# A change to a kernel

A Trainium2 kernel in raw Bass. Each change is traced through the code before it is run; then its result is given, and at the end why.

## The inputs

From the reference program:

~~~python
kernel_name = 'mk_prb_d1_jaxref_r8_18a394'
~~~

The reference program's inputs, by name, type and shape:

~~~text
L0_attn_x: float32 [8, 512, 128]
L0_attn_c_attn_w: float32 [384, 128]
L0_attn_c_attn_b: float32 [384]
L0_attn_q2l_w: float32 [32, 8]
L0_attn_q2l_b: float32 [32]
L0_attn_kv2l_w: float32 [32, 8]
L0_attn_kv2l_b: float32 [32]
L0_attn_l2o_w: float32 [8, 32]
L0_attn_l2o_b: float32 [8]
L0_attn_wqk_w: float32 [32, 32]
L0_attn_wqk_b: float32 [32]
L0_attn_cproj_w: float32 [128, 128]
L0_attn_cproj_b: float32 [128]
L0_ffn_router_w: float32 [7, 128]
L0_ffn_routing_bias: float32 [7]
L0_ffn_sw1: float32 [352, 128]
L0_ffn_sw2: float32 [128, 352]
L0_ffn_sw3: float32 [352, 128]
L0_ffn_ew1: float32 [7, 352, 128]
L0_ffn_ew2: float32 [7, 128, 352]
L0_ffn_ew3: float32 [7, 352, 128]
~~~

## The kernel

This version passes the check below. Parts that the changes do not touch are left out, as marked.

~~~python
import numpy as np
import concourse.bass as bass
from concourse import mybir
from contextlib import ExitStack
F32 = mybir.dt.float32
F32R = mybir.dt.float32r
BF16 = mybir.dt.bfloat16
I32 = mybir.dt.int32
U32 = mybir.dt.uint32
ALU = mybir.AluOpType
ACT = mybir.ActivationFunctionType
AX = mybir.AxisListType
B, T, C = 8, 512, 128
H = 16
HD = C // H
L = 32
I = 352
E = 7
P = 128
N = B * T
NT = N // P
HG = P // L
G_PER_PAIR = H // HG
PAIRS = B // 2
PT = 2 * T
QT = T // P
STEPS = PAIRS * H
GROUPS = STEPS // HG
SLOTS = 5
SBANKS = 3
KROWS = 3 * L
SROWS = KROWS + 2
VW = HD + 1
# ... lines 34 to 36 left out
IC = [P, P, I - 2 * P]
TC = 512
TT = TC // P
CHUNKS = N // TC
CW = C + 2
YRING = 4
ETILES = NT + E - 1
ETABLE = ETILES + 2
MASKED = -3.0e38
SCALE = float(L) ** -0.5
FIRST, LAST = -3, STEPS + 4
# ... lines 48 to 50 left out
TENSOR_ORDER = ('SSTSTTTSSTSTSTST', 'SSSTTTSTSTTSSSTT')
# ... lines 52 to 60 left out
XW = ETABLE // XL
KH, KL, QH, QL = range(4)
XRING = 4
ORDER = list(range(XRING, CHUNKS)) + list(range(XRING))
def columns(**widths):
    at, out = 0, {}
# ... lines 67 to 74 left out
LATE, LATE_W = columns(cosr=T, sinr=T, mask=T, wqk=P, wqk_b=1, lat_b=4)
def packed(table, width, **parts):
    out = np.zeros((P, width), np.float32)
    for name, where in table.items():
        part = np.asarray(parts[name], np.float32)
        out[:, where] = part.reshape(P, -1)
    return out
def key_tile(b, slot):
    return slot if b == 0 else QT - 1 - slot
def prob_at(b, j):
    return (j if b == 0 else QT - 1 - j), (0 if 2 * PW[j] < PCOLS else PCOLS - PW[j])
def shape_constants():
# ... lines 87 to 91 left out
    mask = np.zeros((P, T), np.float32)
# ... lines 93 to 96 left out
    return {
# ... lines 98 to 101 left out
        "cosr": np.tile(cos, (HG, 1)).astype(np.float32),
        "sinr": np.tile(sin * sign, (HG, 1)).astype(np.float32),
# ... lines 104 to 109 left out
def build(nc, d, out):
    ctx = ExitStack()
    with ctx:
        def keep(name, shape, dt):
            return ctx.enter_context(nc.sbuf_tensor(name, shape, dt))
        def sem(name):
            return ctx.enter_context(nc.semaphore(name))
        def under(*parts):
            with ExitStack() as below:
                return [below.enter_context(nc.sbuf_tensor(*part)) for part in parts]
        bank = [ctx.enter_context(nc.psum_tensor(f"bank{i}", [P, 512], F32)) for i in range(8)]
        latent = nc.dram_tensor("latent", [2, 2, C, N], F32, kind="Internal").ap()
        sorted_x = nc.dram_tensor("sorted_x", [ETABLE * P, CW], F32, kind="Internal").ap()
        early = keep("early", [P, EARLY_W], F32)
        tile_expert = keep("tile_expert", [P, ETABLE], I32)
        const_row = keep("const_row", [P, C], F32)
        w13H, = under(("w13H", [C, E, 2 * I], F32R))
        dkq = keep("dkq", [P, 4, 2, PT], F32R)
        attn_stack = ExitStack()
        with attn_stack:
            def sb(name, shape, dt):
                return attn_stack.enter_context(nc.sbuf_tensor(name, shape, dt))
            late = sb("late", [P, LATE_W], F32)
            wout = sb("wout", [C, C], F32)
            wl2 = sb("wl2", [KROWS, 4, P], F32R)
            v_all = sb("v_all", [P, NT, VB, VW], F32)
            w13, w2 = under(("w13", [C, E, 2 * I], F32), ("w2", [P, E, 3, C], F32))
# ... lines 137 to 156 stand in the diff
        rstd = sb("rstd", [P, NT], F32)
        shift = sb("shift", [P, NT], F32)
        fold = sb("fold", [P, FOLD_W], F32)
        shared = sb("shared", [P, SHARED_W], F32)
        wl2_raw = sb("wl2_raw", [KROWS, 4, P], F32)
# ... lines 162 to 174 left out
        hT = sb("hT", [P, 2, 3, TC], F32)
# ... lines 176 to 187 left out
        before, cnt, nt_e, end_e, off_e = (sb(name, [P, E], F32) for name in ("before", "cnt", "nt_e", "end_e",
                                                                             "off_e"))
        tot = pr
        tk1, tk2, tq1, tq2 = (dkq[:, kind, 1, :].bitcast(F32) for kind in range(4))
# ... lines 192 to 203 left out
        cosr, sinr, wqk = late[:, LATE["cosr"]], late[:, LATE["sinr"]], late[:, LATE["wqk"]]
        wqk_b, lat_b = late[:, LATE["wqk_b"]], late[:, LATE["lat_b"]]
# ... lines 206 to 220 left out
        xc_high, xc_low = sem("xc_high"), sem("xc_low")
        qk_ready, qk_high, qk_low = sem("qk_ready"), sem("qk_high"), sem("qk_low")
        latent_out, stk_set = sem("latent_out"), [sem(f"stk_set{G}") for G in range(3)]
        fb_ready, fb_used = sem("fb_ready"), sem("fb_used")
        k0_added, k0_high, k0_low = sem("k0_added"), sem("k0_high"), sem("k0_low")
        q0_added, q0_ready, q0_high, q0_full, q0_low = (sem("q0_added"), sem("q0_ready"), sem("q0_high"),
                                                        sem("q0_full"), sem("q0_low"))
# ... lines 228 to 232 left out
        row_sorted = sem("row_sorted")
        VG = 3
        HALVES = (range(NT // 2, NT), range(NT // 2))
# ... lines 236 to 241 stand in the diff
        X3 = d["x"].rearrange("(t p) c -> p t c", p=P)
        with nc.Block() as block:
            @block.sync
            def _(sp):
                for s, i in enumerate(ORDER):
                    if s >= XRING:
                        sp.wait_ge(xn_ready, TT * (s - XRING + 1))
                        sp.wait_ge(stats_ready, s - XRING + 1)
                    sp.dma_start(x[:, i % XRING, :, :], X3[:, TT * i:TT * (i + 1), :]).then_inc(x_in[i], 16)
                    if s == XRING - 1:
                        sp.dma_start(shared[:], d["shared"]).then_inc(shared_in, 16)
                sp.dma_start(wl2_raw[:], d["wl2"]).then_inc(wl2_in, 16)
                sp.dma_start(late[:], d["late"]).then_inc(late_in, 16)
                def store_base(c):
                    sp.wait_ge(so_added, c + 1)
                    sp.dma_start(out[TC * c:TC * (c + 1), :].rearrange("(t p) c -> p t c", p=P),
                                 x[:, c % XRING, :, :]).then_inc(base_out[c % XRING], 16)
                def reload(c):
                    sp.wait_ge(base_out[c % XRING], 16)
                    sp.dma_start(x[:, c % XRING, :, :], X3[:, TT * c:TT * (c + 1), :]).then_inc(x_again[c % XRING], 16)
                for c in range(CHUNKS):
                    cols = slice(TC * c, TC * (c + 1))
                    sp.wait_ge(qk_high, 2 * c + 2)
                    sp.wait_ge(qk_low, 2 * c + 2)
                    if c == 2:
                        sp.wait_ge(latent_out, 64)
# ... lines 268 to 270 left out
                    if c in (2, 5):
                        G = (2, 5).index(c)
                        for r, hl in enumerate((0, 0, 1)):
                            sp.dma_start(stk[L * r:L * (r + 1), G, :, :].bitcast(F32),
                                         latent[hl, :, L * G:L * (G + 1), 0:PT].rearrange("k i n -> i k n")
                                         ).then_inc(stk_set[G], 16)
                    if c == CHUNKS - 1:
                        sp.wait_ge(fb_ready, len(PIECES))
                        for r, hl in enumerate((0, 0, 1)):
                            sp.dma_start(stk[L * r:L * (r + 1), 0, :, :].bitcast(F32),
                                         latent[hl, :, 2 * L:3 * L, 0:PT].rearrange("k i n -> i k n")
                                         ).then_inc(stk_set[2], 16)
                    if c:
# ... lines 284 to 289 stand in the diff
                for G in range(3):
                    sp.wait_ge(stk_set[G], 48)
            @block.gpsimd
            def _(pool):
# ... lines 294 to 298 left out
                for i in range(ETABLE // 4):
                    pool.dma_start(sorted_x[4 * P * i:4 * P * (i + 1), :].rearrange("(p a) c -> p a c", p=P),
# ... lines 301 to 308 left out
                def add_halves(t1, t2, f, used, added):
                    half = slice(T * f, T * (f + 1))
                    pool.wait_ge(fb_used, used)
                    nc.gpsimd.tensor_tensor(t1[:, half], t1[:, half], t2[:, half], ALU.add).then_inc(added, 1)
# ... lines 313 to 338 left out
            def _(act):
# ... lines 340 to 424 left out
            def _(pe):
# ... lines 426 to 432 left out
                def values(s):
                    for j in groups_of(s):
# ... lines 435 to 437 left out
                        for k, t in enumerate(VGROUPS[j]):
                            w = VB * HD
                            last = nc.tensor.matmul(VBK[j % 2][:, w * k:w * (k + 1)], xnT[:, P * t:P * (t + 1)], wvr,
                                                    start=True, stop=True, skip_group_check=True)
                        last.then_inc(v_ready, 1)
                def fold_heads():
                    pe.wait_ge(fold_in, 16)
                    for g in range(G_PER_PAIR):
                        last = nc.tensor.matmul(FB[:, 0:C], oproj[:, g, :], kvT[:, g, :], start=(g == 0),
                                                stop=(g == G_PER_PAIR - 1), skip_group_check=True)
                    last.then_inc(m1_ready, 1)
                def fold_bias():
                    pe.wait_ge(m1_copied, 1)
                    for g in range(G_PER_PAIR):
                        last = nc.tensor.matmul(FB[:, C:C + 1], oproj[:, g, :], kvb, start=(g == 0),
# ... lines 453 to 478 left out
                def latents(c):
                    for k in range(2):
                        if c:
                            pe.wait_ge(qk_low, 2 * (c - 1) + k + 1)
                        split_product(QB[k][:], wq1H[:, k, :], wq1L[:, k, :], xcH[:, c % 2, :], xcL[:, c % 2, :]
                                      ).then_inc(qk_ready, 1)
                def shared_hidden(c, k):
                    u = 3 * c + k
                    if u >= 2:
                        pe.wait_ge(sh_gate, u - 1)
                    for half in range(2):
                        cols = slice(half * I + P * k, half * I + P * k + IC[k])
                        last = split_product(HB[2 * (u % 2) + half][0:IC[k], :], w13sH[:, cols], w13sL[:, cols],
                                             xcH[:, c % 2, :], xcL[:, c % 2, :])
                    last.then_inc(sh_ready, 1)
                def project(c, place):
                    if (c, place) not in PROJECT:
                        return
                    n = PROJECT[c, place]
                    k, f, ab = PIECES[n]
                    if n == 0:
                        pe.wait_ge(stk_set[0], 48)
                        pe.wait_ge(wl_low, 1)
                        pe.wait_ge(pos_ready, 1)
                    else:
# ... lines 504 to 509 stand in the diff
                    if f:
                        pe.wait_ge(q0_full, f)
# ... lines 512 to 522 stand in the diff
                def prefix():
                    pe.wait_ge(onehot_ready, 1)
                    pe.wait_ge(const_copied, 1)
# ... lines 526 to 530 left out
                pe.wait_ge(xt_copied, CHUNKS)
                pe.wait_ge(v_copied, len(VGROUPS))
                for c in range(CHUNKS):
                    pe.wait_ge(xc_low, c + 1)
                    latents(c)
                    project(c, 0)
                    if c == 0:
                        pe.wait_ge(ws_low, 1)
                    shared_hidden(c, 0)
# ... lines 540 to 554 stand in the diff
                def norm_stats(s):
                    i = ORDER[s]
                    dve.wait_ge(x_in[i], 16)
                    for t in range(TT * i, TT * (i + 1)):
                        last = nc.vector.bn_stats(stats[:, t, :], x[:, i % XRING, t % TT, :])
                    last.then_inc(stats_ready, 1)
                    dve.wait_ge(stats_ready, s + 1)
                    for t in range(TT * i, TT * (i + 1)):
                        last = nc.vector.bn_aggr(mv[:, t, :], stats[:, t, :])
                    last.then_inc(mean_ready, 1)
                    dve.wait_ge(mean_ready, s + 1)
                    nc.vector.tensor_scalar(sd[:, TT * i:TT * (i + 1)], mv[:, TT * i:TT * (i + 1), 1], 1e-5, None,
                                            ALU.add).then_inc(var_ready, 1)
                def inverse(s):
# ... lines 569 to 572 left out
                    nc.vector.scalar_tensor_tensor(shift[:, cols], mv[:, cols, 0], -1.0, rstd[:, cols], ALU.mult,
                                                   ALU.mult).then_inc(rstd_ready, 1)
# ... lines 575 to 702 left out
                def latent_low(c):
                    for k in range(2):
                        dve.wait_ge(qk_high, 2 * c + k + 1)
                        nc.vector.scalar_tensor_tensor(qkL[:, k, :], QB[k][:], b1[:, k:k + 1],
                                                       qkH[:, k, :].bitcast(F32), ALU.add, ALU.subtract
                                                       ).then_inc(qk_low, 1)
                def shared_gate(c, k):
                    u = 3 * c + k
                    dve.wait_ge(sh_silu, u + 1)
                    if c >= 2:
                        dve.wait_ge(so_ready, c - 1)
                    nc.vector.tensor_tensor(hT[0:IC[k], c % 2, k, :], h1[0:IC[k], u % 2, :],
                                            HB[2 * (u % 2) + 1][0:IC[k], :], ALU.mult).then_inc(sh_gate, 1)
                def rope(c, place):
                    if (c, place) not in PROJECT:
                        return
                    n = PROJECT[c, place]
                    k, f, ab = PIECES[n]
                    half = slice(T * f, T * (f + 1))
                    if n == 0:
                        dve.wait_ge(late_in, 16)
                    dve.wait_ge(fb_ready, n + 1)
                    nc.vector.scalar_tensor_tensor(((tq1, tq2), (tk1, tk2))[k][ab][:, half], FB[:],
                                                   lat_b[:, 2 * k + ab:2 * k + ab + 1], (cosr, sinr)[ab],
                                                   ALU.add, ALU.mult).then_inc(fb_used, 1)
                def shared_add(c):
                    dve.wait_ge(so_ready, c + 1)
                    if c >= XRING:
# ... lines 731 to 739 stand in the diff
                    if c + 1 < CHUNKS:
                        low(c + 1)
                    latent_low(c)
# ... lines 743 to 748 stand in the diff
                    route(c, 2)
                    shared_gate(c, 2)
                    rope(c, 2)
# ... lines 752 to 764 stand in the diff
    yn = sb("yn", [P, 2, 2 * QT, C], F32)
    yT = sb("yT", [C, QT * P], F32)
    xres = sb("xres", [P, 2 * QT, C], F32)
    scratch = sb("scratch", [P, 2, T], BF16)
    mx = sb("mx", [P, 2, 2 * QT], F32)
    mxT = sb("mxT", [2 * QT, 2, 2, P], F32R)
    rz = sb("rz", [P, 2 * QT, 2], F32)
# ... lines 772 to 782 left out
    cosr, sinr, mask = late[:, LATE["cosr"]], late[:, LATE["sinr"]], late[:, LATE["mask"]]
    wqk, wqk_b, lat_b = late[:, LATE["wqk"]], late[:, LATE["wqk_b"]], late[:, LATE["lat_b"]]
    S = bank[0:SBANKS]
# ... lines 786 to 799 stand in the diff
    st_ready, exp_done, cut_done, pv_done = sem("st_ready"), sem("exp_done"), sem("cut_done"), sem("pv_done")
    y_copied, z_ready, rz_ready, z_used = sem("y_copied"), sem("z_ready"), sem("rz_ready"), sem("z_used")
# ... lines 802 to 812 left out
    XT, YE, GT = bank[4], bank[5], bank[6:8]
# ... lines 814 to 825 left out
    def turn_part(n):
        pair, part = (n - 20) // H, (n - 20) % H
# ... lines 828 to 836 left out
    with nc.Block() as block:
        @block.sync
        def _(sp):
            def fill(m):
                g, h, slot = m // HG, m % HG, m % SLOTS
                if h == 0 and g:
                    sp.wait_ge(kl_ready, 2 * g)
                    sp.wait_ge(qh_ready, 2 * g)
                    sp.wait_ge(ql_ready, 2 * g)
                if m >= SLOTS:
                    sp.wait_ge(st_ready, 8 * (m - SLOTS) + 8)
                rows = slice(L * h, L * (h + 1))
                for r, parts in enumerate((slice(KH, QH + 1, 2), slice(KH, QL + 1, 3), slice(KL, QH + 1))):
                    sp.dma_start(KQ[L * r:L * (r + 1), :, slot, :].bitcast(F32),
# ... lines 851 to 857 stand in the diff
                    sp.wait_ge(mxT_copied, m + 1)
                    for hl in range(2):
                        sp.dma_start(KQ[KROWS + hl:KROWS + hl + 1, 1, m % SLOTS, :].bitcast(F32),
                                     mxT[:, m % 2, hl, :].bitcast(F32)).then_inc(mx_in[m % 2], 16)
                m = n + 4
                if 0 <= m < STEPS:
                    fill(m)
            for half in range(2):
                sp.wait_ge(o_added, 2 * (PAIRS - 1) + half + 1)
                rows = slice(PT * (PAIRS - 1) + T * half, PT * (PAIRS - 1) + T * (half + 1))
                sp.dma_start(out[rows, :].rearrange("(p t) c -> p t c", t=QT),
                             xres[:, QT * half:QT * (half + 1), :]).then_inc(mixed_out, 16)
        @block.gpsimd
        def _(pool):
            def add_k(G, f):
                half = slice(T * f, T * (f + 1))
                pool.wait_ge(pa_used, 8 * (G - 1) + 2 * f + 2)
                nc.gpsimd.tensor_tensor(tk1[:, half], tk1[:, half], tk2[:, half], ALU.add).then_inc(k_added, 1)
            def add_q(G, f):
                half = slice(T * f, T * (f + 1))
                pool.wait_ge(pa_used, 8 * (G - 1) + 4 + 2 * f + 2)
                nc.gpsimd.tensor_tensor(tq1[:, half], tq1[:, half], tq2[:, half], ALU.add).then_inc(q_added, 1)
# ... lines 880 to 884 left out
            def low_q(G, f):
                half = slice(T * f, T * (f + 1))
                pool.wait_ge(qf_ready, 2 * (G - 1) + f + 1)
                nc.gpsimd.tensor_tensor(dkq[:, QL, G % 2, half], tq2[:, half], dkq[:, QH, G % 2, half].bitcast(F32),
                                        ALU.subtract).then_inc(ql_ready, 1)
            WORK = {(0, 0): (add_q, 1, 1),
# ... lines 891 to 894 left out
                    (2, 0): (add_k, 0, 1),
                    (3, -1): (add_q, 0, 0),
# ... lines 897 to 909 stand in the diff
                for slot in range(QT):
                    if 0 <= n < STEPS:
                        pool.wait_ge(exp_done, 8 * n + 2 * slot + 2)
                        step = min(PW[slot], PCOLS - PW[slot])
                        diag = prob[:, n % 4, slot, 0:2 * step].rearrange("p (b k) -> p b k", b=2)[:, :, 0:P]
                        nc.gpsimd.affine_select(out=diag, in_=diag, compare_op=ALU.is_ge, fill=0.0, base=0,
                                                pattern=[[0, 2], [1, P]], channel_multiplier=-1
                                                ).then_inc(cut_done, 1)
                    turn(n, slot)
            pool.wait_ge(mixed_out, 16 * (PAIRS + 1))
            for t in range(ETILES):
# ... lines 921 to 924 left out
                pool.indirect_dma_start(out, bass.IndirectOffsetOnAxis(token[:, t:t + 1], 0), ye[:, t % YRING, :],
                                        None, compute_op=ALU.add).then_inc(scattered[t % 2], 16)
# ... lines 927 to 929 left out
        def _(act):
            def high_k(G, f):
                half = slice(T * f, T * (f + 1))
                act.wait_ge(k_added, 2 * (G - 1) + f + 1)
                if G >= 2 and f == 0:
                    for m in range(HG * (G - 2), HG * (G - 1)):
                        act.wait_ge(filled[m % SLOTS], 48 * (m // SLOTS + 1))
                nc.scalar.copy(dkq[:, KH, G % 2, half], tk1[:, half]).then_inc(kh_ready, 1)
# ... lines 938 to 950 left out
            def high_q(G, f):
                half = slice(T * f, T * (f + 1))
                act.wait_ge(wq_ready, 2 * (G - 1) + f + 1)
                nc.scalar.activation(dkq[:, QH, G % 2, half], M[:], ACT.Identity, bias=wqk_b).then_inc(qh_ready, 1)
            def full_q(G, f):
                half = slice(T * f, T * (f + 1))
                nc.scalar.activation(tq2[:, half], M[:], ACT.Identity, bias=wqk_b).then_inc(qf_ready, 1)
# ... lines 958 to 973 left out
            def load_w13(es):
                if es.start == 0:
                    act.wait_ge(pa_ready, 8 * GROUPS - 8)
                    act.wait_ge(kl_ready, 2 * GROUPS - 2)
                    act.wait_ge(wq_ready, 2 * GROUPS - 2)
# ... lines 979 to 994 stand in the diff
                    load_latents(G + 1, part)
                if n in ROWS_AT:
                    load_rows(ROWS_AT[n])
                if n in W13_AT:
                    load_w13(slice(*W13_AT[n]))
                if n == W2_AT:
                    act.dma_start(w2[:], d["w2"]).then_inc(w2_in, 16)
                if n in (STEPS, STEPS + 2):
                    copy_xT((n - STEPS) // 2)
                if n % H == 8 and 0 <= n - H < STEPS:
                    pair = n // H - 1
                    act.wait_ge(o_added, 2 * pair + 2)
                    act.dma_start(out[PT * pair:PT * (pair + 1), :].rearrange("(f p t) c -> p f (t c)", f=2, t=QT),
# ... lines 1008 to 1013 left out
                for i in range(9):
# ... lines 1015 to 1040 left out
                    if i < 8 and 0 <= n < STEPS:
# ... lines 1042 to 1045 left out
                        cell, at = prob_at(b, j)
# ... lines 1047 to 1062 left out
        def _(pe):
# ... lines 1064 to 1069 left out
            def value_round(pair, j, first, final):
                batches, head = 2 * pair // H, 2 * pair % H
                if first:
                    if pair:
                        pe.wait_ge(y_copied, pair)
                    else:
                        pe.wait_ge(y_clear, 1)
                    pe.wait_ge(cut_done, 8 * pair + 8)
                c0 = T - PW[j]
                for b in range(2):
                    cell, at = prob_at(b, j)
                    for hp in range(2):
                        q = 2 * b + hp
                        last = nc.tensor.matmul(Y[L * q:L * q + VW, c0:T],
                                                v_all[:, 2 * QT * batches + QT * b + j, head + hp, :],
                                                prob[:, (2 * pair + hp) % 4, cell, at:at + PW[j]],
                                                start=first, stop=final, skip_group_check=True)
                if final:
                    last.then_inc(pv_done, 1)
            def project(G, part, ab):
                f = part % 2
                kd = 2 - 2 * (part // 2) + ab
# ... lines 1092 to 1102 stand in the diff
                nc.tensor.matmul(out_, wH, aL, start=False, stop=False)
                return nc.tensor.matmul(out_, wL, aH, start=False, stop=True)
            def x_transpose(t):
                if t % XW == 0:
                    pe.wait_ge(xs_in[t // XW], 16)
                if t == 0:
                    pe.wait_ge(exp_done, 8 * STEPS)
# ... lines 1110 to 1112 left out
            def expert_of(t):
                return pe.value_load(tile_expert[0:1, t:t + 1], min_val=0, max_val=E - 1)
            e_of = {}
            def hidden(t):
# ... lines 1117 to 1123 left out
                for half in range(2):
                    cols = slice(I * half, I * (half + 1))
                    last = split_product(bank[2 * (t % 2) + half][:, 0:I], xsH[:, t % 2, :], xsL[:, t % 2, :],
# ... lines 1127 to 1130 left out
            def gate_transpose(u):
# ... lines 1132 to 1134 left out
                for k in range(3):
                    last = nc.tensor.transpose(GT[u % 2][0:IC[k], P * k:P * (k + 1)],
                                               gg[:, u % 2, P * k:P * k + IC[k]], ident)
                last.then_inc(gT_ready, 1)
            def last_product(u):
# ... lines 1140 to 1144 left out
                for k in range(3):
                    last = nc.tensor.matmul(YE[:, P * (u % 2):P * (u % 2 + 1)], gT[0:IC[k], u % 2, k, :],
# ... lines 1147 to 1149 left out
            def scores(m, i):
                b = i % 2
                q = QT - 1 - key_tile(b, i // 2)
                w = max(P * (q + 1), 2 * P)
                k = 8 * m + i
                if i == 0:
                    pe.wait_ge(filled[m % SLOTS], 48 * (m // SLOTS + 1))
                if k >= SBANKS:
                    pe.wait_ge(s_max, k - SBANKS + 1)
                nc.tensor.matmul(S[k % SBANKS][:, 0:w], KQ[0:KROWS, 1, m % SLOTS, T * b + P * q:T * b + P * (q + 1)],
                                 KQ[0:KROWS, 0, m % SLOTS, T * b:T * b + w], start=True, stop=True).then_inc(s_ready, 1)
            def scores_by_key(n, i):
# ... lines 1162 to 1171 left out
                nc.tensor.matmul(ST[b][:, 0:T - q0], KQ[0:SROWS, 0, n % SLOTS, T * b + P * j:T * b + P * (j + 1)],
                                 KQ[0:SROWS, 1, n % SLOTS, T * b + q0:T * (b + 1)], start=True, stop=True
                                 ).then_inc(st_ready, 1)
            def latent_scores(G, f):
                pe.wait_ge(q_added, 2 * (G - 1) + f + 1)
# ... lines 1177 to 1185 stand in the diff
                if n == STEPS:
                    x_transpose(0)
                if n == STEPS + 2:
                    x_transpose(1)
                    hidden(0)
                kinds = TENSOR_ORDER[n % 2]
                for at in range(len(kinds) + 1):
                    m = n + 1
                    if at == MAX_T_AT[n % 2] and 0 <= m < STEPS:
                        pe.wait_ge(s_max, 8 * m + 8)
                        m_free()
                        nc.tensor.transpose(MXT, mx[:, m % 2, :], ident).then_inc(mxT_ready, 1)
                        issued["mx"] += 1
# ... lines 1199 to 1202 left out
                    if at == YT_AT[n % 2] and pair is not None:
                        m_free()
                        for t in range(QT):
                            last = nc.tensor.transpose(M[:, P * t:P * (t + 1)], yn[:, pair % 2, QT * f + t, :], ident)
                        last.then_inc(ynT_ready, 1)
# ... lines 1208 to 1212 left out
                    if (n % 2, at) == SUMS_AT and pair is not None:
                        pe.wait_ge(y_copied, pair + 1)
                        m_free()
                        Z = M[:].rearrange("p (b q c) -> p q b c", b=2, q=QT)
                        for q in range(QT):
                            last = nc.tensor.transpose(Z[:, q], ysb[:, P * q:P * (q + 1)], ident)
                        last.then_inc(z_ready, 1)
                        issued["z"] += 1
                    pair, f = out_part(n)
                    if at == OUT_AT[n % 2] and pair is not None:
                        m_free()
                        for t in range(QT):
                            last = nc.tensor.matmul(M[:, C * t:C * (t + 1)], yT[:, P * t:P * (t + 1)], wout[:],
                                                    start=True, stop=True, skip_group_check=True)
                        last.then_inc(out_ready, 1)
                        issued["o"] += 1
                    pair = values_of(n)
                    if (n % 2, at) in VALUES_AT and pair is not None:
                        for j, first, final in VALUES_AT[n % 2, at]:
# ... lines 1232 to 1238 stand in the diff
            x_transpose(2)
            pe.wait_ge(z_used, STEPS // 2)
            for half in range(2):
                for t in range(QT):
                    last = nc.tensor.transpose(bank[2 + half][:, P * t:P * (t + 1)],
                                               yn[:, (PAIRS - 1) % 2, QT * half + t, :], ident)
                last.then_inc(ynT_ready, 1)
            gate_transpose(0)
            for half in range(2):
                pe.wait_ge(ynT_copied, 2 * (PAIRS - 1) + half + 1)
                for t in range(QT):
                    last = nc.tensor.matmul((Y, M)[half][:, C * t:C * (t + 1)], (yT, ysb)[half][:, P * t:P * (t + 1)],
                                            wout[:], start=True, stop=True, skip_group_check=True)
                last.then_inc(out_ready, 1)
# ... lines 1253 to 1255 left out
            for t in range(2, ETILES + 2):
# ... lines 1257 to 1259 left out
                    x_transpose(t + 2)
                if t <= ETILES:
                    gate_transpose(t - 1)
# ... lines 1263 to 1270 stand in the diff
                t1, t2 = ((tk1, tk2), (tq1, tq2))[part // 2]
                kd = 2 - 2 * (part // 2) + ab
                if G > 1 and part // 2 == 0 and ab == 0:
                    dve.wait_ge(kl_ready, 2 * (G - 2) + f + 1)
                if G > 1 and part // 2 == 1 and ab == 0:
# ... lines 1276 to 1283 stand in the diff
                    dve.wait_ge(h_ready, t - 1)
                nc.vector.tensor_tensor(xsL[:, t % 2, :], XT[:, P * (t % 2):P * (t % 2 + 1)],
                                        xsH[:, t % 2, :].bitcast(F32), ALU.subtract).then_inc(xs_low, 1)
            def split_expert(e):
                if e == 0:
                    for m in range(STEPS - HG, STEPS):
                        dve.wait_ge(filled[m % SLOTS], 48 * (m // SLOTS + 1))
                dve.wait_ge(w13_in[W13_PART[e]], 16)
                nc.vector.tensor_copy(w13H[:, e, :], w13[:, e, :]).then_inc(w_high, 1)
                dve.wait_ge(w_high, e + 1)
# ... lines 1294 to 1302 stand in the diff
                    if (n, i) in SPLIT:
                        split_expert(SPLIT[n, i])
                    if n in (STEPS + 1, STEPS + 2) and i == 0:
                        low_xT(n - STEPS - 1)
                    m = n + 1
                    if i == MAX_LOW_AT[n % 2] and 0 <= m < STEPS:
# ... lines 1309 to 1312 left out
                    if i == OUT_ADD_AT[n % 2] and pair is not None:
# ... lines 1314 to 1316 left out
                        nc.vector.tensor_tensor(rows, rows, M[:], ALU.add).then_inc(o_added, 1)
                    for ab in range(2):
                        if i == ROPE_AT[n % 2][ab] and live(G):
                            rope(G, part, ab)
                    pair = row_sums(n)
                    if i == SUMS_USED_AT and pair is not None:
                        Z = M[:].rearrange("p (t h c) -> p t h c", t=2 * QT, h=2)
# ... lines 1324 to 1327 left out
                        if head == 0 and batches >= 2:
                            dve.wait_ge(ynT_ready, 2 * (batches - 1))
# ... lines 1330 to 1350 stand in the diff
                    dve.wait_ge(silu_done, t + 1)
                    if t >= 2:
                        dve.wait_ge(gT_ready, t - 1)
                    nc.vector.tensor_tensor(gg[:, t % 2, :], g1[:, t % 2, :], bank[2 * (t % 2) + 1][:, 0:I], ALU.mult
                                            ).then_inc(gate_done, 1)
                if t % XW == 0:
                    last = min(t + XW, ETILES)
                    rows = (xs_early[:, t:last] if t < XV * XW else xs_late[:, t - XV * XW:last - XV * XW])
                    dve.wait_ge(xs_in[t // XW], 16)
                    nc.vector.tensor_copy(token[:, t:last], rows[:, :, C + 1]).then_inc(tokens_ready, 1)
                if t + 2 < ETILES:
                    low_xT(t + 2)
                if t == 0:
                    for half in range(2):
                        dve.wait_ge(out_ready, 2 * (PAIRS - 1) + half + 1)
                        rows = xres[:, QT * half:QT * (half + 1), :].rearrange("p t c -> p (t c)")
                        nc.vector.tensor_tensor(rows, rows, (Y, M)[half][:], ALU.add).then_inc(o_added, 1)
# ... lines 1368 to 1389 left out
def kernel(L0_attn_x, L0_attn_c_attn_w, L0_attn_c_attn_b, L0_attn_q2l_w, L0_attn_q2l_b, L0_attn_kv2l_w,
# ... lines 1391 to 1400 left out
    kinds = np.stack([block_diagonal(w.T, HG) for w in (q2l, q2l[swap], kv2l, kv2l[swap])], axis=1)
# ... lines 1402 to 1413 left out
    arrays = {
# ... lines 1415 to 1424 left out
        "late": packed(LATE, LATE_W, cosr=k["cosr"], sinr=k["sinr"], mask=k["mask"],
                       wqk=block_diagonal(wqk.T, HG), wqk_b=np.tile(a(L0_attn_wqk_b), HG),
                       lat_b=np.stack([np.tile(z, HG) for z in (q2lb, q2lb[swap], kv2lb, kv2lb[swap])], axis=1)),
        "wl2": np.tile(kinds, (3, 1, 1)),
# ... lines 1429 to 1440 left out
~~~

## The check

Each version is built for the chip and then run in the instruction-level simulator with its race detector on. The run must end, and the outputs must be finite and agree with the reference within bounds. A version can fail by a data race, a semaphore race, a deadlock, NaN or inf, wrong values, a read of memory that it has not written, or a refusal by the build. The simulator fills memory that was never written with NaN and refuses most reads of bytes that still belong to an earlier tile. The race detector takes semaphore waits and drains, with what follows from them, as order. Queue order serves between TensorE's matmuls and transposes, except in the row-tile case below; on another engine it does not order a compute instruction's write after an earlier compute instruction's read, whatever the distance. It also counts as data races, when nothing orders them, two engines on one PSUM bank and 32-partition quadrant, reads included; two matmuls from different row tiles of one tiling mode into one bank and quadrant; and two Pool instructions in which different Q7 cores both read or both write the same 16 partitions, the cores being counted from each operand's start partition. A wait on an engine's compute instruction covers its earlier compute instructions. Most reads of SBUF or PSUM bytes last written under another tensor's name are refused, padding included.

## Change 1, to the kernel above

~~~diff
--- before.py
+++ after.py
@@ -137,20 +137,25 @@
             w13L, = under(("w13L", [C, E, 2 * I], F32R))
             stk = sb("stk", [KROWS, 2, 2, PT], F32R)
             turns = [sb(name, [P, PT], F32) for name in ("tk1", "tk2", "tq1", "tq2")]
+            KQ_first, = under(("KQ_first", [P, 2, SLOTS, PT], F32R))
+            filled = [sem(f"filled{i}") for i in range(SLOTS)]
+            pa_ready, pa_used = sem("pa_ready"), sem("pa_used")
+            shared_state = (KQ_first, turns, filled, pa_ready, pa_used)
             base_out = [sem(f"base_out{i}") for i in range(XRING)]
             prologue(nc, d, bank, sem, early, tile_expert, const_row, wout, wl2, v_all, late, stk, dkq, latent, sorted_x, out,
-                     base_out)
+                     base_out, shared_state)
             attention(nc, d, bank, sem, sb, early, late, wout, wl2, v_all, stk, turns, dkq, (w13, w13H, w13L, w2),
-                      latent, tile_expert, const_row, sorted_x, out, under, base_out)
+                      latent, tile_expert, const_row, sorted_x, out, under, base_out, shared_state)
 def prologue(nc, d, bank, sem, early, tile_expert, const_row, wout, wl2, v_all, late, stk, dkq, latent, sorted_x, out,
-             base_out):
+             base_out, shared_state):
+    KQ_first, turns, filled, pa_ready, pa_used = shared_state
     tmp = ExitStack()
     with tmp:
         def sb(name, shape, dt):
             return tmp.enter_context(nc.sbuf_tensor(name, shape, dt))
         x = sb("x", [P, XRING, TT, C], F32)
+        xnT = sb("xnT", [C, N], F32)
         xn = sb("xn", [P, NT, CW], F32)
-        xnT = sb("xnT", [C, N], F32)
         stats = sb("stats", [P, NT, 6], F32)
         mv = sb("mv", [P, NT, 2], F32)
         sd = sb("sd", [P, NT], F32)
@@ -236,6 +241,8 @@
         VGROUPS = [list(ts[k:k + VG]) for ts in HALVES for k in range(0, len(ts), VG)]
         def groups_of(s):
             return [j for j, ts in enumerate(VGROUPS) if ts[-1] // TT == ORDER[s]]
+        def shared_bank(c):
+            return SY if c < CHUNKS - 1 else HB[0]
         PIECES = [(k, f, ab) for k in (1, 0) for f in range(2) for ab in range(2)]
         PROJECT = {(3, 2): 0, (4, 1): 1, (4, 2): 2, (5, 1): 3, (5, 2): 4, (6, 0): 5, (6, 1): 6, (6, 2): 7}
         XT, VBK, HB, QB, SY, FB = bank[0:2], bank[2:4], bank[0:4], bank[4:6], bank[6], bank[7]
@@ -284,6 +291,16 @@
                         store_base(c - 1)
                     if 2 <= c < 2 + XRING:
                         reload(c - 2 + XRING)
+                sp.wait_ge(xc_high, CHUNKS)
+                sp.wait_ge(xc_low, CHUNKS)
+                for i in range(2):
+                    sp.wait_ge(base_out[i], 32)
+                sp.wait_ge(k0_low, 2)
+                sp.wait_ge(q0_high, 2)
+                sp.wait_ge(q0_low, 2)
+                for r, parts in enumerate((slice(KH, QH + 1, 2), slice(KH, QL + 1, 3), slice(KL, QH + 1))):
+                    sp.dma_start(KQ_first[L * r:L * (r + 1), :, 0, :].bitcast(F32),
+                                 dkq[0:L, parts, 0, :].bitcast(F32)).then_inc(filled[0], 16)
                 store_base(CHUNKS - 1)
                 sp.wait_ge(latent_out, 32 * CHUNKS)
                 sp.wait_ge(late_in, 16)
@@ -504,6 +521,16 @@
                         pe.wait_ge(fb_used, n)
                     nc.tensor.matmul(FB[:], wl2[:, 2 * k + ab, :], stk[:, 0, k, T * f:T * (f + 1)], start=True, stop=True
                                      ).then_inc(fb_ready, 1)
+                def project_next(n):
+                    part, ab = n // 2, n % 2
+                    k, f = 1 - part // 2, part % 2
+                    if n == 0:
+                        pe.wait_ge(stk_set[1], 48)
+                        pe.wait_ge(qk_low, 2 * CHUNKS)
+                    if n >= 2:
+                        pe.wait_ge(pa_used, n - 1)
+                    nc.tensor.matmul(QB[n % 2][:], wl2[:, 2 * k + ab, :], stk[:, 1, k, T * f:T * (f + 1)], start=True,
+                                     stop=True).then_inc(pa_ready, 1)
                 def query_product(f):
                     pe.wait_ge(q0_added, f + 1)
                     pe.wait_ge(fb_used, len(PIECES))
@@ -512,11 +539,11 @@
                     nc.tensor.matmul(FB[:], wqk, tq1[:, T * f:T * (f + 1)], start=True, stop=True).then_inc(q0_ready, 1)
                 def shared_out(c):
                     pe.wait_ge(sh_gate, 3 * c + 3)
-                    if c:
+                    if 0 < c < CHUNKS - 1:
                         pe.wait_ge(so_added, c)
                     for t in range(TT):
                         for k in range(3):
-                            last = nc.tensor.matmul(SY[:, C * t:C * (t + 1)], hT[0:IC[k], c % 2, k, P * t:P * (t + 1)],
+                            last = nc.tensor.matmul(shared_bank(c)[:, C * t:C * (t + 1)], hT[0:IC[k], c % 2, k, P * t:P * (t + 1)],
                                                     w2s[0:IC[k], k, :], start=(k == 0), stop=(k == 2),
                                                     skip_group_check=True)
                     last.then_inc(so_ready, 1)
@@ -540,15 +567,25 @@
                     if c == 1:
                         prefix()
                     project(c, 1)
+                    if c == CHUNKS - 1:
+                        break
                     shared_hidden(c, 1)
                     shared_hidden(c, 2)
                     project(c, 2)
-                    if c == 7:
-                        query_product(1)
                     if c:
                         shared_out(c - 1)
-                    if c == 6:
+                    if c == CHUNKS - 2:
                         query_product(0)
+                project_next(0)
+                shared_hidden(CHUNKS - 1, 1)
+                project_next(1)
+                query_product(1)
+                shared_out(CHUNKS - 2)
+                project_next(2)
+                project_next(3)
+                shared_hidden(CHUNKS - 1, 2)
+                for n in range(4, 8):
+                    project_next(n)
                 shared_out(CHUNKS - 1)
             @block.vector
             def _(dve):
@@ -731,9 +768,16 @@
                         dve.wait_ge(x_again[c % XRING], 16)
                     for t in range(TT * c, TT * (c + 1)):
                         row = x[:, c % XRING, t % TT, :]
-                        last = nc.vector.scalar_tensor_tensor(row, SY[:, C * (t % TT):C * (t % TT + 1)],
+                        last = nc.vector.scalar_tensor_tensor(row, shared_bank(c)[:, C * (t % TT):C * (t % TT + 1)],
                                                               w_shared[:, t:t + 1], row, ALU.mult, ALU.add)
                     last.then_inc(so_added, 1)
+                def rope_next(n):
+                    part, ab = n // 2, n % 2
+                    half = slice(T * (part % 2), T * (part % 2 + 1))
+                    kd = 2 - 2 * (part // 2) + ab
+                    dve.wait_ge(pa_ready, n + 1)
+                    nc.vector.scalar_tensor_tensor(turns[n // 4 * 2 + ab][:, half], QB[n % 2][:], lat_b[:, kd:kd + 1],
+                                                   (cosr, sinr)[ab], ALU.add, ALU.mult).then_inc(pa_used, 1)
                 low(0)
                 clip_logits()
                 for c in range(CHUNKS):
@@ -743,6 +787,8 @@
                     rope(c, 0)
                     route(c, 0)
                     shared_gate(c, 0)
+                    if c == CHUNKS - 1:
+                        break
                     rope(c, 1)
                     route(c, 1)
                     shared_gate(c, 1)
@@ -752,13 +798,23 @@
                     route(c, 3)
                     if c:
                         shared_add(c - 1)
+                rope_next(0)
+                shared_gate(CHUNKS - 1, 1)
+                rope_next(1)
+                shared_add(CHUNKS - 2)
+                rope_next(2)
+                rope_next(3)
+                shared_gate(CHUNKS - 1, 2)
+                for n in range(4, 8):
+                    rope_next(n)
                 shared_add(CHUNKS - 1)
 def attention(nc, d, bank, sem, sb, early, late, wout, wl2, v_all, stk, turns, dkq, expert_weights, latent, tile_expert,
-              const_row, sorted_x, out, under, base_out):
+              const_row, sorted_x, out, under, base_out, shared_state):
     _, g1 = under(("before_g1", [P, (SLOTS - 1) * PT], F32), ("g1", [P, 2, I], F32))
     _, gg = under(("before_gg", [P, (2 * SLOTS - 1) * PT], F32), ("gg", [P, 2, I], F32))
-    KQ = sb("KQ", [P, 2, SLOTS, PT], F32R)
-    tk1, tk2, tq1, tq2 = turns
+    KQ = shared_state[0]
+    sb("KQ_room", [P, 2, SLOTS, PT], F32R)
+    _, (tk1, tk2, tq1, tq2), filled, pa_ready, pa_used = shared_state
     w13, w13H, w13L, w2 = expert_weights
     prob = sb("prob", [P, 4, QT, PCOLS], F32)
     ysb = sb("ysb", [P, T], F32)
@@ -786,14 +842,10 @@
     ST = bank[SBANKS:SBANKS + 2]
     Y, PA, M = bank[5], bank[6], bank[7]
     MXT = M[0:2 * QT, 0:P]
-    def projected(G, part, ab):
-        return PA if G > 1 else (PA, ST[0], ST[1])[(2 * part + ab) % 3]
     y_clear, minus_set, ones_set = sem("y_clear"), sem("minus_set"), sem("ones_set")
     stk_in = [sem(f"stk_in{i}") for i in range(2)]
-    pa_ready, pa_used = sem("pa_ready"), sem("pa_used")
     k_added, q_added, kh_ready, kl_ready = sem("k_added"), sem("q_added"), sem("kh_ready"), sem("kl_ready")
     wq_ready, qh_ready, qf_ready, ql_ready = sem("wq_ready"), sem("qh_ready"), sem("qf_ready"), sem("ql_ready")
-    filled = [sem(f"filled{i}") for i in range(SLOTS)]
     mx_in = [sem(f"mx_in{i}") for i in range(2)]
     s_ready, s_max = sem("s_ready"), sem("s_max")
     mxT_ready, mxT_high, mxT_copied = sem("mxT_ready"), sem("mxT_high"), sem("mxT_copied")
@@ -851,7 +903,6 @@
                                  dkq[rows, parts, g % 2, :].bitcast(F32)).then_inc(filled[slot], 16)
             for i in range(XRING):
                 sp.wait_ge(base_out[i], 32)
-            fill(0)
             for n in range(FIRST, LAST):
                 m = n + 1
                 if 0 <= m < STEPS:
@@ -897,13 +948,14 @@
                     (3, 0): (low_k, 0, 0)}
             def turn(n, slot):
                 G, part = chunk(n)
-                if (part, slot) in WORK:
+                if (part, slot) in WORK and (n, slot) != (FIRST, 0):
                     op, back, f = WORK[part, slot]
                     if live(G - back):
                         op(G - back, f)
+            add_q(1, 0)
+            add_q(1, 1)
             add_k(1, 0)
             add_k(1, 1)
-            add_q(1, 0)
             low_k(1, 0)
             for n in range(FIRST, LAST):
                 turn(n, -1)
@@ -979,16 +1031,16 @@
                     act.wait_ge(ql_ready, 2 * GROUPS - 2)
                 act.dma_start(w13[:, es, :], d["w13"][:, es, :]).then_inc(w13_in[W13_PART[es.start]], 16)
             ROWS_AT, W2_AT = {4: 3, 20: 4, 51: 0, 53: 1, 55: 2}, 62
+            high_q(1, 0)
+            full_q(1, 0)
+            for f in range(2):
+                high_k(1, f)
             act.wait_ge(minus_set, 1)
             for i in range(XRING):
                 act.wait_ge(base_out[i], 32)
             act.dma_start(KQ[KROWS:SROWS, 0, :, :].bitcast(F32).rearrange("h s (a n) -> h (s a) n", n=T),
                           ysb[0:SROWS - KROWS, :].unsqueeze(1).to_broadcast([SROWS - KROWS, SLOTS * PT // T, T])
                           ).then_inc(ones_set, 16)
-            for f in range(2):
-                high_k(1, f)
-            high_q(1, 0)
-            full_q(1, 0)
             for n in range(FIRST, LAST):
                 G, part = chunk(n)
                 if part < 3 and live(G + 1):
@@ -1092,11 +1144,8 @@
                 use = 8 * (G - 1) + 2 * part + ab
                 if part == 0 and ab == 0 and G >= 3:
                     pe.wait_ge(stk_in[G % 2], 48 * ((G - 1) // 2))
-                if G >= 2:
-                    pe.wait_ge(pa_used, use)
-                elif use >= 3:
-                    pe.wait_ge(pa_used, use - 2)
-                nc.tensor.matmul(projected(G, part, ab)[:], wl2[:, kd, :], stk[:, G % 2, 1 - part // 2, T * f:T * (f + 1)], start=True,
+                pe.wait_ge(pa_used, use)
+                nc.tensor.matmul(PA[:], wl2[:, kd, :], stk[:, G % 2, 1 - part // 2, T * f:T * (f + 1)], start=True,
                                  stop=True).then_inc(pa_ready, 1)
             def split_product(out_, wH, wL, aH, aL):
                 nc.tensor.matmul(out_, wH, aH, start=True, stop=False)
@@ -1177,9 +1226,8 @@
                 m_free()
                 nc.tensor.matmul(M[:], wqk, tq1[:, T * f:T * (f + 1)], start=True, stop=True).then_inc(wq_ready, 1)
                 issued["wq"] += 1
-            for part in range(4):
-                for ab in range(2):
-                    project(1, part, ab)
+            for i in range(8):
+                scores(0, i)
             latent_scores(1, 0)
             for n in range(FIRST, LAST):
                 G, part = chunk(n)
@@ -1232,7 +1280,7 @@
                             value_round(pair, j, first, final)
                     if at < len(kinds):
                         i = kinds[:at].count(kinds[at])
-                        if kinds[at] == "S" and 0 <= n + 2 < STEPS:
+                        if kinds[at] == "S" and 1 <= n + 2 < STEPS:
                             scores(n + 2, i)
                         if kinds[at] == "T" and 0 <= n < STEPS:
                             scores_by_key(n, i)
@@ -1263,8 +1311,6 @@
                 last_product(t - 2)
         @block.vector
         def _(dve):
-            nc.vector.memset(ysb[0:SROWS - KROWS, :], -1.0).then_inc(minus_set, 1)
-            nc.vector.memset(Y[:], 0.0).then_inc(y_clear, 1)
             def rope(G, part, ab):
                 f = part % 2
                 half = slice(T * f, T * (f + 1))
@@ -1276,8 +1322,21 @@
                     dve.wait_ge(wq_ready, 2 * (G - 2) + f + 1)
                     dve.wait_ge(ql_ready, 2 * (G - 2) + f + 1)
                 dve.wait_ge(pa_ready, 8 * (G - 1) + 2 * part + ab + 1)
-                nc.vector.scalar_tensor_tensor((t1, t2)[ab][:, half], projected(G, part, ab)[:], lat_b[:, kd:kd + 1], (cosr, sinr)[ab],
+                nc.vector.scalar_tensor_tensor((t1, t2)[ab][:, half], PA[:], lat_b[:, kd:kd + 1], (cosr, sinr)[ab],
                                                ALU.add, ALU.mult).then_inc(pa_used, 1)
+            def row_max(m, i):
+                b = i % 2
+                q = QT - 1 - key_tile(b, i // 2)
+                w = P * (q + 1)
+                k = 8 * m + i
+                dve.wait_ge(s_ready, k + 1)
+                if k >= 2:
+                    dve.wait_ge(s_max, k - 1)
+                if i == 0 and m >= 2:
+                    dve.wait_ge(mxT_ready, m - 1)
+                nc.vector.tensor_tensor_reduce(scratch[:, i % 2, 0:w], S[k % SBANKS][:, 0:w], mask[:, T - w:T],
+                                               1.0, MASKED, ALU.add, ALU.max,
+                                               mx[:, m % 2, QT * b + q:QT * b + q + 1]).then_inc(s_max, 1)
             def low_xT(t):
                 dve.wait_ge(xs_high, t + 1)
                 if t >= 2:
@@ -1294,9 +1353,10 @@
                 nc.vector.tensor_tensor(w13L[:, e, :], w13[:, e, :], w13H[:, e, :].bitcast(F32), ALU.subtract
                                         ).then_inc(w_low, 1)
             SPLIT = {(62, 2): 0, (62, 4): 1, (62, 6): 2, (63, 1): 3, (63, 3): 4, (63, 5): 5, (64, 1): 6}
-            for part in range(4):
-                for ab in range(2):
-                    rope(1, part, ab)
+            for i in range(8):
+                row_max(0, i)
+            nc.vector.memset(ysb[0:SROWS - KROWS, :], -1.0).then_inc(minus_set, 1)
+            nc.vector.memset(Y[:], 0.0).then_inc(y_clear, 1)
             for n in range(FIRST, LAST):
                 G, part = chunk(n)
                 for i in range(9):
@@ -1330,21 +1390,8 @@
                         o = yn[:, batches % 2, :, HD * head:HD * (head + 2)].rearrange("p t (h d) -> p t h d", h=2)
                         nc.vector.tensor_tensor(o, Z[:, :, :, 0:HD], rz[:].unsqueeze(3).to_broadcast([P, 2 * QT, 2, HD]),
                                                 ALU.mult).then_inc(z_used, 1)
-                    if i < 8 and 0 <= n + 2 < STEPS:
-                        m = n + 2
-                        b = i % 2
-                        q = QT - 1 - key_tile(b, i // 2)
-                        w = P * (q + 1)
-                        k = 8 * m + i
-                        dve.wait_ge(s_ready, k + 1)
-                        if k >= 2:
-                            dve.wait_ge(s_max, k - 1)
-                        if i == 0 and m >= 2:
-                            dve.wait_ge(mxT_ready, m - 1)
-                        nc.vector.tensor_tensor_reduce(scratch[:, i % 2, 0:w], S[k % SBANKS][:, 0:w], mask[:, T - w:T],
-                                                       1.0, MASKED, ALU.add, ALU.max,
-                                                       mx[:, m % 2, QT * b + q:QT * b + q + 1]
-                                                       ).then_inc(s_max, 1)
+                    if i < 8 and 1 <= n + 2 < STEPS:
+                        row_max(n + 2, i)
             dve.wait_ge(xres_in, 32 * PAIRS)
             for t in range(ETILES + 2):
                 if t < ETILES:
~~~

### Trace

1. The hunks, in order:
- `KQ_first` [P,2,5,1024] is placed above `turns` by `under`. `filled`, `pa_ready`, `pa_used` move up, and `xnT` and `xn` swap places.
- `shared_bank(c)`: `SY` for c<7, `HB[0]` for c=7.
- SP performs the first KQ fill in the prologue.
- `project_next` goes through QB (banks 4, 5), counting on `pa_ready`.
- `shared_out` takes the new bank and a narrower wait.
- The PE loop breaks at c=7 and a tail follows.
- `shared_add` takes the new bank, `rope_next` is added, and DVE gets a break and a tail.
- In attention, `KQ` is `KQ_first` plus a `KQ_room` reservation.
- `projected`, the moved semaphores and `fill(0)` go.
- Pool issues both `add_q(1, f)` first and skips one turn. ACT starts with `high_q`, `full_q`, `high_k`.
- PE and DVE run scores and maxima of step 0 ahead, then the memsets.

2. Addresses, counted in floats from the end of `turns`. `x` is 4·4·128=2048, so it holds 0..2047, 512 per ring slot. `xnT` holds 2048..6143 and `xn`, 32·130=4160, holds 6144..10303. `KQ_first[:,0,0,:]` is 0..1023, exactly x slots 0 and 1. `KQ_first[:,1,0,:]` starts at 5·1024=5120 and ends at 6143, which is `xnT` columns 3072..4095, chunks 6 and 7. The swap keeps `xn`, and any scatter still reading it, out of these bytes.

3. Are x slots 0 and 1 finished? SP waits `base_out[i], 32` for i=0,1. Slot 0 is stored for c=0 and c=4, slot 1 for c=1 and c=5, 16 each, so 32 is both stores. Before store 4 come reload 4, `x_again` and `shared_add(4)`, each waited. Slot 3, still needed by `store_base(7)`, is at 1536..2047 and untouched. Closed.

4. Are the `xnT` readers finished? The chunk splits count on `xc_high` and `xc_low`, waited to 8. The value matmuls precede the latents on PE. SP has waited `qk_high` 16, which rests on `qk_ready` from later PE instructions, and a wait covers earlier ones. Closed for the printed readers.

5. Are the source bytes ready? The DMAs read `dkq[0:L, parts, 0, :]`, kinds KH, KL, QH, QL, both halves. SP waits `k0_low` 2, `q0_high` 2 and `q0_low` 2. The missing `k0_high` should follow from the low subtraction, which reads KH; its lines are left out. The three destinations are rows 0..31, 32..63 and 64..95, 48 on `filled[0]`. That is the value `scores(0, 0)` waits for. The first loop fill is n=-3, m=1, so slot 0 is neither missed nor filled twice. The next user, m=5, waits `st_ready` 8.

6. QB reuse. `project_next(0)` waits `qk_low` 16, DVE's last read of both banks. `latent_low` itself waits `qk_high`, which covers the ScalarE reads. For n=2 the wait is `pa_used` 1, for n=7 it is 6: the use n-2 of the same bank. `rope_next(n)` waits `pa_ready` n+1. `stk_set[1]` 48 comes from the three DMAs SP issues at c=5.

7. Operands of the moved work. n=0 gives k=1, f=0, weight 2; n=3 gives part 1, ab=1, weight 3, f=1; n=7 gives part 3, k=0, weight 1, f=1. The old `kd = 2 - 2*(part//2) + ab` gives the same weights. `turns[n // 4 * 2 + ab]` gives tk1,tk2 for n<4 and tq1,tq2 after. Prologue's own tk/tq names lie in `dkq` parity 1, so they do not collide.

8. Bank 0 for the last shared output. u=22 uses HB[0],HB[1]; u=23 uses HB[2],HB[3]. `shared_out(7)` waits `sh_gate` 24, past the gate of u=22, which had waited `sh_silu` 23. Both readers of banks 0 and 1 are therefore done. The dropped `so_added` 7 wait guarded SY, not used here. `shared_add(7)` waits `so_ready` 8. The groups of one t close before the next start, so the Trainium skill's whole-bank clearing of written bits by a first matmul loses no open sum.

9. Can the tails lock? PE: next 0, hidden u=22 (needs gate 21, from c=6), next 1, query product 1, out 6 (needs `sh_gate` 21 and `so_added` 6), next 2 (`pa_used` 1), next 3, hidden u=23 (`sh_gate` 22), next 4..7, out 7. DVE: rope 0, gate u=22, rope 1, add 6 (`so_ready` 7), rope 2, 3, gate u=23, ropes, add 7. Every wait points at an earlier position on the other queue. `sh_gate` 22 for u=23 is the gate of u=21, issued at c=7 place 0, and besides its `sh_silu` count `shared_gate(7, k)` needs only `so_ready` 6.

10. Two open dependences in the tail. `query_product(1)` now precedes hidden u=23; it waits `q0_full` 1 from ACT. If ACT did that copy after the silu of u=23 it would lock; the ACT lines are left out. Query product 0 is issued at c=6, which fits an earlier copy. DVE also drops `route(7, 1)` to `route(7, 3)`; the body is left out, so whether any has work cannot be told. No printed line shows a failure in either.

11. Attention entry on Pool: `add_q(1,0)` waits `pa_used` 6 and `add_q(1,1)` waits 8, both reached. The latter is the one skipped at (FIRST, 0), so `q_added` totals stay. ACT's `high_q(1,0)` waits `wq_ready` 1, after PE's eight scores. DVE's `row_max(0, i)` raises `s_max`, which releases score 3 onward at `s_max` 1. DVE waits for none of the ACT work here. `full_q` writes tq2 after `wq_ready` 1, itself after `q_added` 1. Pool's `low_k(1,0)` follows both `add_k`, which ACT needs for `high_k`.

12. Step 0 removal: the loop guard `1 <= n + 2` starts at n=-1 with m=1, k=8. The transpose at n=-1 for m=0 waits `s_max` 8, reached. Group 2 projections into PA wait `pa_used` 8 and up. The first rewrite of dkq parity 0 waits the fills of m=0..3. The memset of Y (bank 5) still precedes `value_round` by `y_clear`; scores use banks 0..2.

13. Names and space. `KQ_first` is written and read under one name; rows 96, 97 are written by the ones DMA and mx DMAs through the same tensor. The ones DMA and `fill(1)` still wait all four `base_out` at 32. `KQ_room` has the same shape at the same stack level, so g1, gg and later tensors keep their places and SBUF does not grow.

14. The riskiest new access is the fill over x and `xnT` inside the prologue. It is closed by `base_out` 32 and `xc_high`/`xc_low` 8, with `qk_high` covering PE. What remains is the unseen ACT order and routing places. The forecast is a pass.

Verdict before the run: it passes the check (chance of passing: 83 in 100).

### Result

The version passed the check.

## Why change 1 passed

A near version read memory that it had not written, or went out of bounds:

~~~text
RuntimeError: Attempt to read data for sbuf tensor KQ (id: 70) accessed memory that's potentially conflicting with
  - KQ_first (line 119, 
~~~

From that version to this one:

~~~diff
--- before.py
+++ after.py
@@ -813,5 +813,6 @@
     _, g1 = under(("before_g1", [P, (SLOTS - 1) * PT], F32), ("g1", [P, 2, I], F32))
     _, gg = under(("before_gg", [P, (2 * SLOTS - 1) * PT], F32), ("gg", [P, 2, I], F32))
-    KQ = sb("KQ", [P, 2, SLOTS, PT], F32R)
+    KQ = shared_state[0]
+    sb("KQ_room", [P, 2, SLOTS, PT], F32R)
     _, (tk1, tk2, tq1, tq2), filled, pa_ready, pa_used = shared_state
     w13, w13H, w13L, w2 = expert_weights
~~~

The first KQ fill now happens in the prologue, through `KQ_first`. Attention later reads those bytes in `scores` and `scores_by_key`. The check refuses most reads of bytes last written under another tensor's name. The near version allocated `KQ = sb("KQ", ...)` at that place, and its message names a read for `KQ` conflicting with `KQ_first`. The passing version sets `KQ = shared_state[0]`, so the SP fills, the ones row, the mx rows and the PE reads use one tensor. `sb("KQ_room", ...)` has the same shape and, with the prologue and `under` stacks closed, only reserves the room so that later tensors do not land on it. The rule comes from the check and the message. The addresses in the near version likely coincide, so a chip would likely read the same data; not run.

The other risk is the overlay on prologue data. Slot 0 of kind 0 covers x ring slots 0 and 1, closed by `sp.wait_ge(base_out[i], 32)` for both. Slot 0 of kind 1 covers floats 5120 to 6143, which after the swap is `xnT` columns 3072 to 4095. It is closed by `xc_high` and `xc_low` at 8 and the earlier `qk_high` 16. `k0_low`, `q0_high` and `q0_low` at 2 guard the source.

The trace in hindsight. The forecast was right. Step 13 decided the naming question: one name for writes and reads, with `KQ_room` holding the place. Steps 2 to 5 closed the overlay on `x` and `xnT`. Step 5 (`k0_high` behind `k0_low`) and step 10 (ACT order around `q0_full`, the dropped `route` calls for the last chunk) rested on left-out lines. The result settles them for the simulator: no deadlock arose, and the dropped `route(7, 1)` to `route(7, 3)` cost nothing the check measures.

To carry over. When a fill is hoisted into an earlier phase through an overlaid tensor, check that later readers use that same tensor object and that a reservation keeps its bytes free. Then map the filled bytes onto the earlier phase's tensors and find a completion wait for each.
